# A change to a kernel

A Trainium2 kernel in Tile. Each change is traced through the code before it is run; then its result is given, and at the end why.

## The inputs

From the reference program:

~~~python
kernel_name = 'mk_seq_preln_d1_jaxref_r4_f49497'
_drawn_inputs = setup_inputs
def setup_inputs(seed: int=0):
    np.random.seed(seed)
    _w = jnp.asarray
    def _L0_attn_setup():
        import jax, jax.numpy as jnp
        import numpy as np
        D_MODEL = 512
        GN_EPS = 1e-05
        key = jax.random.key(seed)
        ks = jax.random.split(key, 6)
        B, T, D = (4, 512, D_MODEL)
        s = 1.0 / np.sqrt(D)
        return {'x': jax.random.normal(ks[0], (B, T, D), dtype=jnp.float32), 'Wr': jax.random.normal(ks[1], (D, D), dtype=jnp.float32) * s, 'Wk': jax.random.normal(ks[2], (D, D), dtype=jnp.float32) * s, 'Wv': jax.random.normal(ks[3], (D, D), dtype=jnp.float32) * s, 'Wo': jax.random.normal(ks[4], (D, D), dtype=jnp.float32) * s, 'decay': jnp.ones((D,), dtype=jnp.float32) * 0.99, 'gn_weight': jnp.ones((D,), dtype=jnp.float32), 'gn_bias': jnp.zeros((D,), dtype=jnp.float32)}
    _L0_attn_in = _L0_attn_setup()
    def _L0_ffn_setup():
        import jax, jax.numpy as jnp
        import numpy as np
        E = 64
        K = 4
        H = 512
        I = 384
        C = 64
        B, S = (1, 512)
        key = jax.random.key(seed)
        ks = jax.random.split(key, 8)
        sh = 1.0 / np.sqrt(H).astype(np.float32)
        si = 1.0 / np.sqrt(I).astype(np.float32)
        return {'x': jax.random.normal(ks[0], (B, S, H), jnp.float32), 'w_router': jax.random.normal(ks[1], (E, H), jnp.float32) * sh, 'w_gate': jax.random.normal(ks[2], (E, H, I), jnp.float32) * sh, 'w_up': jax.random.normal(ks[3], (E, H, I), jnp.float32) * sh, 'w_down': jax.random.normal(ks[4], (E, I, H), jnp.float32) * si, 'w_sh_gate': jax.random.normal(ks[5], (H, I), jnp.float32) * sh, 'w_sh_up': jax.random.normal(ks[6], (H, I), jnp.float32) * sh, 'w_sh_down': jax.random.normal(ks[7], (I, H), jnp.float32) * si}
    _L0_ffn_in = _L0_ffn_setup()
    _d = {'L0_attn_x': _L0_attn_in['x'], 'L0_attn_Wr': _L0_attn_in['Wr'], 'L0_attn_Wk': _L0_attn_in['Wk'], 'L0_attn_Wv': _L0_attn_in['Wv'], 'L0_attn_Wo': _L0_attn_in['Wo'], 'L0_attn_decay': _L0_attn_in['decay'], 'L0_attn_gn_weight': _L0_attn_in['gn_weight'], 'L0_attn_gn_bias': _L0_attn_in['gn_bias'], 'L0_ffn_w_router': _L0_ffn_in['w_router'], 'L0_ffn_w_gate': _L0_ffn_in['w_gate'], 'L0_ffn_w_up': _L0_ffn_in['w_up'], 'L0_ffn_w_down': _L0_ffn_in['w_down'], 'L0_ffn_w_sh_gate': _L0_ffn_in['w_sh_gate'], 'L0_ffn_w_sh_up': _L0_ffn_in['w_sh_up'], 'L0_ffn_w_sh_down': _L0_ffn_in['w_sh_down']}
    _x0 = _d['L0_attn_x']
    _d['L0_attn_x'] = jax.random.normal(jax.random.fold_in(jax.random.key(seed), 1), (2, 1024, 512), dtype=_x0.dtype)
    del _x0
    return _d
def setup_inputs(seed=0):
    import zlib
    import numpy as np
    out = dict(_drawn_inputs(seed))
    spreads = {'L0_attn_decay': (0.9900000095367432, 0.2),
     'L0_attn_gn_weight': (1.0, 0.2),
     'L0_attn_gn_bias': (0.0, 0.1)}
    factors = {}
    for name, (base, spread) in spreads.items():
        noise = np.random.default_rng([zlib.crc32(name.encode()), seed]).standard_normal(out[name].shape)
        drawn = base * np.exp(spread * noise) if base else spread * noise
        out[name] = jnp.asarray(drawn.astype(out[name].dtype))
    for name, factor in factors.items():
        out[name] = (out[name] * factor).astype(out[name].dtype)
    return out
~~~

## The kernel

This version passes the check below.

~~~python
import math
from contextlib import ExitStack
import concourse.bass as bass
import concourse.tile as tile
from concourse import mybir
from concourse.masks import make_identity, make_upper_triangular
from concourse._compat import with_exitstack
F32 = mybir.dt.float32
F32R = mybir.dt.float32r
BF16 = mybir.dt.bfloat16
I32 = mybir.dt.int32
U32 = mybir.dt.uint32
AF = mybir.ActivationFunctionType
ALU = mybir.AluOpType
AX = mybir.AxisListType
PSUM = bass.MemoryType.PSUM
DRAM = bass.MemoryType.DRAM
LN_EPS = 1e-5
GN_EPS = 1e-5
SCALE_MIN = 1e-10
DECAY_MIN = 1e-7
LN2_HI = 0.693359375
LN2_LO = math.log(2.0) - LN2_HI
EXP_TERMS = 10
P = 128
B, T = 2, 1024
N, D, E, I = B * T, 512, 64, 384
K = 4
C = 64
KC = D // P
IC = I // P
G = 512
NT = N // P
NG = N // G
TG = G // P
GB = T // G
TB = T // P
SPARE = C
NW = KC * P
@with_exitstack
def preln_decay_attn_moe_kernel(
    ctx: ExitStack,
    tc: tile.TileContext,
    x: bass.AP,
    w_kvr: bass.AP,
    woT: bass.AP,
    decay: bass.AP,
    gn_w: bass.AP,
    gn_b: bass.AP,
    w_routerT: bass.AP,
    w_gate: bass.AP,
    w_up: bass.AP,
    w_down: bass.AP,
    w_sh_gate: bass.AP,
    w_sh_up: bass.AP,
    w_sh_down: bass.AP,
    out: bass.AP,
):
    nc = tc.nc
    const = ctx.enter_context(tc.tile_pool(name="const", bufs=1))
    small = ctx.enter_context(tc.tile_pool(name="small", bufs=3))
    dram = ctx.enter_context(tc.tile_pool(name="dram", bufs=1, space=DRAM))
    ps_tr = ctx.enter_context(tc.tile_pool(name="ps_tr", bufs=2, space=PSUM))
    ps_mm = ctx.enter_context(tc.tile_pool(name="ps_mm", bufs=5, space=PSUM))
    ps_tab = ctx.enter_context(tc.tile_pool(name="ps_tab", bufs=1, space=PSUM))
    xn_d = dram.tile([N + SPARE, D], F32, name="xn_d")
    def mm_tile(name):
        return ps_mm.tile([P, 512], F32, tag="mm", name=name)
    def tr_tile(name):
        return ps_tr.tile([P, 4, P], F32, tag="tr", name=name)
    ident = const.tile([P, P], F32, name="ident")
    make_identity(nc, ident)
    eps = const.tile([P, 1], F32, name="eps")
    nc.vector.memset(eps, LN_EPS)
    neg_half = const.tile([P, 1], F32, name="neg_half")
    nc.vector.memset(neg_half, -0.5)
    before = const.tile([P, P], BF16, name="before")
    ones_bf = const.tile([P, P], BF16, name="ones_bf")
    mean_mat = const.tile([P, P], F32, name="mean_mat")
    iota_e = const.tile([P, E], F32, name="iota_e")
    iota_c = const.tile([P, 2, C], F32, name="iota_c")
    tok_1 = const.tile([P, NT], F32, name="tok_1")
    spare_1 = const.tile([P, 1], F32, name="spare_1")
    w_rt = const.tile([P, KC, E], F32, name="w_rt")
    zero = const.tile([P, 1], F32, name="zero")
    nc.vector.memset(zero, 0.0)
    dec = const.tile([P, KC], F32, name="dec")
    gw = const.tile([P, KC], F32, name="gw")
    gb = const.tile([P, KC], F32, name="gb")
    dd = const.tile([P, KC], F32, name="dd")
    xn2T = {}
    xn2pool0 = ctx.enter_context(tc.tile_pool(name="xn2pool0", bufs=1))
    for g in range(GB):
        xn2T[g] = xn2pool0.tile([P, KC, G], F32, tag=f"xn2T_{g}", name=f"xn2T_{g}")
    def row_rstd(var, name):
        ve = small.tile([P, 1], F32, name=f"{name}_ve")
        nc.vector.tensor_scalar(ve, var, LN_EPS, None, ALU.add)
        rstd = small.tile([P, 1], F32, name=f"{name}_rstd")
        nc.gpsimd.tensor_tensor(rstd, ve, neg_half, ALU.pow)
        return rstd
    def row_stats(xt):
        st = small.tile([P, 6], F32, name="ln_st")
        nc.vector.bn_stats(st, xt)
        mv = small.tile([P, 2], F32, name="ln_mv")
        nc.vector.bn_aggr(mv, st)
        return mv[:, 0:1], row_rstd(mv[:, 1:2], "ln")
    def row_norm(xt, dst, mean, rstd):
        nmr = small.tile([P, 1], F32, name="ln_nmr")
        nc.vector.tensor_scalar(nmr, mean, rstd, -1.0, ALU.mult, ALU.mult)
        nc.scalar.activation(dst, xt, AF.Identity, bias=nmr, scale=rstd)
    def mm3(ps, lh, ll, rh, rl, first, last):
        nc.tensor.matmul(ps, lh, rh, start=first, stop=False)
        nc.tensor.matmul(ps, lh, rl, start=False, stop=False)
        nc.tensor.matmul(ps, ll, rh, start=False, stop=last)
    late = tc.alloc_tile_pool(name="late", bufs=1, side="right")
    lio = tc.alloc_tile_pool(name="lio", bufs=2, side="right")
    otp = tc.alloc_tile_pool(name="otp", bufs=10, side="right")
    aw = tc.alloc_tile_pool(name="aw", bufs=1)
    xin = tc.alloc_tile_pool(name="xin", bufs=3)
    xntp = tc.alloc_tile_pool(name="xntp", bufs=2)
    atmp = tc.alloc_tile_pool(name="atmp", bufs=2)
    xts = {}
    X2BUFS = 4
    def load_x(t):
        xt = xin.tile([P, D], F32, tag="x", name=f"x_{t}")
        nc.sync.dma_start(xt, x[t * P : (t + 1) * P, :])
        xts[t] = xt
    w_hl = [aw.tile([P, 2, 3, NW], F32R, tag=f"w_{c}", name=f"w_hl_{c}") for c in range(KC)]
    stages = {}
    def load_w(c):
        kv = otp.tile([P, 2, NW], F32, tag="oT", name=f"stage_kv_{c}")
        nc.sync.dma_start(kv, w_kvr[c, :, 0:2, :])
        r = otp.tile([P, NW], F32, tag="oT", name=f"stage_r_{c}")
        nc.sync.dma_start(r, w_kvr[c, :, 2, :])
        stages[c] = (kv, r)
    def split_w(c, lo_engine):
        kv, r = stages[c]
        nc.scalar.copy(w_hl[c][:, 0, 0:2, :], kv)
        lo_engine.tensor_tensor(w_hl[c][:, 1, 0:2, :], kv, w_hl[c][:, 0, 0:2, :].bitcast(F32), ALU.subtract)
        nc.scalar.copy(w_hl[c][:, 0, 2, :], r)
        lo_engine.tensor_tensor(w_hl[c][:, 1, 2, :], r, w_hl[c][:, 0, 2, :].bitcast(F32), ALU.subtract)
    load_x(0)
    load_x(1)
    load_x(2)
    load_w(0)
    load_x(3)
    nc.gpsimd.dma_start(dec, decay)
    nc.gpsimd.dma_start(gw, gn_w)
    nc.gpsimd.dma_start(gb, gn_b)
    xnTs = {}
    ln1 = {}
    def norm_stats(t):
        ln1[t] = row_stats(xts[t])
    def norm_apply(t):
        row_norm(xts[t], xts[t], *ln1.pop(t))
    def norm_turn(t):
        g, i = divmod(t, TG)
        if i == 0:
            xnTs[g] = xntp.tile([P, 2, KC, G], F32R, tag="xnT", name=f"xnT_{g}")
        xt = xts.pop(t)
        tr = tr_tile("tr_a")
        for c in range(KC):
            nc.tensor.transpose(tr[:, c, :], xt[:, c * P : (c + 1) * P], ident)
        cols = slice(i * P, (i + 1) * P)
        nc.scalar.copy(xnTs[g][:, 0, :, cols], tr)
        nc.vector.tensor_tensor(
            xnTs[g][:, 1, :, cols], tr, xnTs[g][:, 0, :, cols].bitcast(F32), ALU.subtract
        )
    for t in range(TG):
        norm_stats(t)
        if t > 0:
            norm_apply(t - 1)
            norm_turn(t - 1)
        if t == 0:
            split_w(0, nc.gpsimd)
        if t == 1:
            load_x(TG)
        if t == 2:
            load_x(TG + 1)
    norm_apply(TG - 1)
    norm_turn(TG - 1)
    z = small.tile([P, KC], F32, name="z")
    nc.vector.tensor_scalar(z, dec, -1.0, 80.0, ALU.mult, ALU.min)
    nc.vector.tensor_scalar(z, z, -80.0, None, ALU.max)
    n_i = small.tile([P, KC], I32, name="n_i")
    nc.vector.tensor_scalar(n_i, z, 1.0 / math.log(2.0), None, ALU.mult)
    n_f = small.tile([P, KC], F32, name="n_f")
    nc.vector.tensor_copy(n_f, n_i)
    f = small.tile([P, KC], F32, name="f")
    nc.vector.scalar_tensor_tensor(f, n_f, -LN2_HI, z, ALU.mult, ALU.add)
    nc.vector.scalar_tensor_tensor(f, n_f, -LN2_LO, f, ALU.mult, ALU.add)
    pow2 = small.tile([P, KC], I32, name="pow2")
    nc.vector.tensor_scalar(pow2, n_f, 127.0, float(1 << 23), ALU.add, ALU.mult)
    nc.vector.tensor_scalar(dd, f, 1.0 / math.factorial(EXP_TERMS), None, ALU.mult)
    for i in range(EXP_TERMS - 1, 0, -1):
        nc.vector.scalar_tensor_tensor(dd, dd, 1.0 / math.factorial(i), f, ALU.add, ALU.mult)
    nc.vector.scalar_tensor_tensor(dd, dd, 1.0, pow2.bitcast(F32), ALU.add, ALU.mult)
    nc.vector.tensor_scalar(dd, dd, 1.0, None, ALU.add)
    nc.vector.reciprocal(dd, dd)
    nc.vector.tensor_scalar(dd, dd, DECAY_MIN, None, ALU.max)
    before_f = otp.tile([P, P], F32, tag="oT", name="before_f")
    make_upper_triangular(nc, before_f, val=1.0, diag=False)
    nc.vector.tensor_copy(before, before_f)
    nc.vector.memset(ones_bf, 1.0)
    nc.vector.memset(mean_mat, 1.0 / P)
    nc.gpsimd.iota(
        iota_e, [[1, E]], base=0, channel_multiplier=0, allow_small_or_imprecise_dtypes=True
    )
    any_iota = dict(allow_small_or_imprecise_dtypes=True)
    nc.gpsimd.iota(iota_c, [[0, 2], [1, C]], base=0, channel_multiplier=0, **any_iota)
    nc.gpsimd.iota(tok_1, [[P, NT]], base=1, channel_multiplier=1, **any_iota)
    for h in range(2):
        nc.gpsimd.iota(spare_1[h * C : (h + 1) * C, :], [[0, 1]], base=N + 1, channel_multiplier=1, **any_iota)
    carry = late.tile([P, B, KC], F32, name="carry")
    w_end = late.tile([P, KC], F32, name="w_end")
    stats = [late.tile([P, GB, KC, 6], F32, name=f"st_{b}") for b in range(B)]
    outTs = {}
    def state_mm(g, c):
        xnT = xnTs[g]
        ps = {}
        for n, name in enumerate("kvr"):
            ps[name] = mm_tile(f"ps_{name}")
            for kc in range(KC):
                ws = slice(kc * P, (kc + 1) * P)
                mm3(
                    ps[name],
                    w_hl[c][:, 0, n, ws],
                    w_hl[c][:, 1, n, ws],
                    xnT[:, 0, kc, :],
                    xnT[:, 1, kc, :],
                    kc == 0,
                    kc == KC - 1,
                )
        return ps
    def state_rest(g, c, ps):
        b, h = divmod(g, GB)
        dcol = dd[:, c : c + 1].to_broadcast([P, G])
        kv = atmp.tile([P, G], F32, name="kv")
        if h == 0:
            nc.vector.memset(kv[:, 0:1], 1.0 / SCALE_MIN)
            nc.vector.tensor_tensor_scan(
                kv[:, 1:], dcol[:, 1:], zero.to_broadcast([P, G - 1]), kv[:, 0:1], ALU.mult, ALU.add
            )
            if b == 0:
                nc.vector.tensor_copy(w_end[:, c : c + 1], kv[:, G - 1 : G])
        else:
            nc.vector.tensor_tensor_scan(
                kv, dcol, zero.to_broadcast([P, G]), w_end[:, c : c + 1], ALU.mult, ALU.add
            )
        nc.vector.scalar_tensor_tensor(kv, kv, 1.0, ps["k"], ALU.min, ALU.mult)
        nc.vector.tensor_tensor(kv, kv, ps["v"], ALU.mult)
        r = atmp.tile([P, G], F32, name="r")
        nc.scalar.activation(r, ps["r"], AF.Sigmoid)
        nc.vector.tensor_tensor_scan(
            kv,
            dcol,
            kv,
            0.0 if h == 0 else carry[:, b, c : c + 1],
            ALU.mult,
            ALU.add,
        )
        if h < GB - 1:
            nc.vector.tensor_copy(carry[:, b, c : c + 1], kv[:, G - 1 : G])
        nc.gpsimd.tensor_tensor(r, r, kv, ALU.mult)
        nc.vector.bn_stats(stats[b][:, h, c, :], r)
        oT = otp.tile([P, 2, G], F32R, tag="oT", name=f"oT_{g}_{c}")
        nc.scalar.copy(oT[:, 0, :], r)
        nc.gpsimd.tensor_tensor(oT[:, 1, :], r, oT[:, 0, :].bitcast(F32), ALU.subtract)
        outTs[g, c] = oT
    wo_hl = late.tile([P, 2, KC, D], F32R, name="wo_hl")
    row_b = late.tile([P, D], F32, name="row_b")
    row_w = late.tile([P, D], F32, name="row_w")
    ones_r = late.tile([P, P], F32R, name="ones_r")
    ones_f = late.tile([P, P], F32, name="ones_f")
    nc.vector.memset(ones_f, 1.0)
    nc.vector.tensor_copy(ones_r, ones_f)
    def load_wo(c):
        st = otp.tile([P, 2, D], F32, tag="oT", name=f"stage_o_{c}")
        nc.sync.dma_start(st[:, 0, :], woT[c * P : (c + 1) * P, :])
        return st
    def prepare_wo(c, st):
        gbc = small.tile([P, P], F32, name="gbc", bufs=1)
        nc.vector.tensor_scalar(gbc, ones_f, gb[:, c : c + 1], None, ALU.mult)
        nc.vector.tensor_scalar(st[:, 1, :], st[:, 0, :], gw[:, c : c + 1], None, ALU.mult)
        nc.scalar.copy(wo_hl[:, 0, c, :], st[:, 1, :])
        nc.gpsimd.tensor_tensor(
            wo_hl[:, 1, c, :], st[:, 1, :], wo_hl[:, 0, c, :].bitcast(F32), ALU.subtract
        )
        pb = mm_tile("ps_rb")
        nc.tensor.matmul(pb, gbc, st[:, 0, :], start=True, stop=True)
        if c == 0:
            nc.scalar.copy(row_b, pb)
        else:
            nc.vector.tensor_tensor(row_b, row_b, pb, ALU.add)
    def sum_wo():
        pw = mm_tile("ps_rw")
        for c in range(KC):
            for h in range(2):
                nc.tensor.matmul(
                    pw,
                    ones_r,
                    wo_hl[:, h, c, :],
                    start=(c == 0 and h == 0),
                    stop=(c == KC - 1 and h == 1),
                )
        nc.scalar.copy(row_w, pw)
    gn = {}
    def group_norm(b):
        mv = small.tile([P, 2], F32, name="gn_mv")
        nc.vector.bn_aggr(mv, stats[b].rearrange("p h c s -> p (h c s)"))
        ps = mm_tile("ps_gn")
        nc.tensor.matmul(ps[:, 0:1], mean_mat, mv[:, 0:1], start=True, stop=True)
        nmean = small.tile([P, 1], F32, name="gn_nmean")
        nc.vector.tensor_scalar(nmean, ps[:, 0:1], -1.0, None, ALU.mult)
        dm = small.tile([P, 1], F32, name="gn_dm")
        nc.vector.tensor_tensor(dm, mv[:, 0:1], nmean, ALU.add)
        dev = small.tile([P, 1], F32, name="gn_dev")
        nc.vector.scalar_tensor_tensor(dev, dm, dm, mv[:, 1:2], ALU.mult, ALU.add)
        ps = mm_tile("ps_gn")
        nc.tensor.matmul(ps[:, 0:1], mean_mat, dev, start=True, stop=True)
        rstd = row_rstd(ps[:, 0:1], f"gn{b}")
        nmr = small.tile([P, 1], F32, name="gn_nmr")
        nc.vector.tensor_tensor(nmr, nmean, rstd, ALU.mult)
        row = late.tile([P, D], F32, name=f"gn_row", bufs=1)
        nc.vector.scalar_tensor_tensor(row, row_w, nmr, row_b, ALU.mult, ALU.add)
        gn[b] = (rstd, row)
    runs = {-1: None}
    table = ps_tab.tile([P, 512], F32, name="table")
    tiles = {}
    def out_load(t):
        xt = lio.tile([P, D], F32, tag="x2", name=f"x2_{t}", bufs=X2BUFS)
        nc.sync.dma_start(xt, x[t * P : (t + 1) * P, :])
        tiles[t] = dict(xt=xt)
    def out_mm(t):
        g, i = divmod(t, TG)
        cols = slice(i * P, (i + 1) * P)
        po = mm_tile("ps_o")
        for c in range(KC):
            mm3(
                po,
                outTs[g, c][:, 0, cols],
                outTs[g, c][:, 1, cols],
                wo_hl[:, 0, c, :],
                wo_hl[:, 1, c, :],
                c == 0,
                c == KC - 1,
            )
        tiles[t]["po"] = po
    def out_stats(t):
        q = tiles[t]
        rstd, row = gn[t // TB]
        xt = q["xt"]
        nc.gpsimd.tensor_tensor(xt, xt, row, ALU.add)
        nc.vector.scalar_tensor_tensor(xt, q["po"], rstd, xt, ALU.mult, ALU.add)
        nc.sync.dma_start(out[t * P : (t + 1) * P, :], xt)
        q["ln"] = row_stats(xt)
    def out_norm(t):
        q = tiles[t]
        xn = lio.tile([P, D], F32, tag="xn", name=f"xn_{t}")
        row_norm(q["xt"], xn, *q["ln"])
        nc.sync.dma_start(xn_d[t * P : (t + 1) * P, :], xn)
        q["xn"] = xn
    def out_turn(t):
        q = tiles[t]
        g, i = divmod(t, TG)
        tr = tr_tile("tr_b")
        for c in range(KC):
            nc.tensor.transpose(tr[:, c, :], q["xn"][:, c * P : (c + 1) * P], ident)
        q["xT"] = xn2T[g][:, :, i * P : (i + 1) * P]
        nc.scalar.copy(q["xT"], tr)
    def route_top(t):
        q = tiles[t]
        pl = mm_tile("ps_l")
        for c in range(KC):
            nc.tensor.matmul(
                pl[:, :E], q["xT"][:, c, :], w_rt[:, c, :], start=(c == 0), stop=(c == KC - 1)
            )
        top = small.tile([P, 8], F32, name="top")
        nc.vector.max(top, pl[:, :E])
        idx = small.tile([P, 8], U32, name="idx")
        nc.vector.max_index(idx, top, pl[:, :E])
        idx_f = small.tile([P, K], F32, name="idx_f")
        nc.vector.tensor_copy(idx_f, idx[:, :K])
        hot = small.tile([P, K, E], BF16, name="hot")
        nc.vector.tensor_tensor(
            hot,
            iota_e.unsqueeze(1).to_broadcast([P, K, E]),
            idx_f.unsqueeze(2).to_broadcast([P, K, E]),
            ALU.is_equal,
        )
        mask = small.tile([P, E], BF16, name="mask")
        with nc.allow_low_precision(reason="sums of ones, at most K"):
            nc.vector.tensor_reduce(mask, hot.rearrange("p k e -> p e k"), AX.X, ALU.add)
        zt = small.tile([P, K], F32, name="sm_z")
        nc.vector.tensor_scalar(zt, top[:, :K], top[:, 0:1], None, ALU.subtract)
        s = small.tile([P, K], F32, name="sm_s")
        nc.scalar.activation(s, zt, AF.Sigmoid)
        if t < NT - 1:
            if t == 0:
                runs[t] = mask
            else:
                runs[t] = small.tile([P, E], BF16, name="run")
                nc.vector.tensor_tensor(runs[t], runs[t - 1], mask, ALU.add)
        q.update(hot=hot, mask=mask, s=s)
    def route_slots(t):
        q = tiles.pop(t)
        hot, s = q["hot"], q["s"]
        pr = mm_tile("ps_rank")
        nc.tensor.matmul(pr[:, :E], before, q["mask"], start=True, stop=(t == 0))
        if t > 0:
            nc.tensor.matmul(pr[:, :E], ones_bf, runs[t - 1], start=False, stop=True)
        w = small.tile([P, K], F32, name="sm_q")
        nc.vector.tensor_scalar(w, s, -1.0, 1.0, ALU.mult, ALU.add)
        nc.vector.reciprocal(w, w)
        nc.vector.tensor_tensor(w, s, w, ALU.mult)
        tot = small.tile([P, 1], F32, name="sm_tot")
        nc.vector.tensor_reduce(tot, w, AX.X, ALU.add)
        nc.vector.reciprocal(tot, tot)
        vals = small.tile([P, K, 3], F32R, name="vals")
        nc.vector.tensor_copy(vals[:, :, 0], tok_1[:, t : t + 1].to_broadcast([P, K]))
        nc.vector.tensor_scalar(w, w, tot, None, ALU.mult)
        nc.vector.tensor_copy(vals[:, :, 1], w)
        nc.vector.tensor_tensor(vals[:, :, 2], w, vals[:, :, 1].bitcast(F32), ALU.subtract)
        entry = lio.tile([P, K, 3, E], F32R, name="entry")
        nc.gpsimd.tensor_tensor(
            entry,
            hot.unsqueeze(2).to_broadcast([P, K, 3, E]),
            vals.bitcast(F32).unsqueeze(3).to_broadcast([P, K, 3, E]),
            ALU.mult,
        )
        places = small.tile([P, K, E], F32, name="places", bufs=1)
        nc.vector.tensor_tensor(places, hot, pr[:, :E].unsqueeze(1).to_broadcast([P, K, E]), ALU.mult)
        rank = small.tile([P, K], F32, name="rank")
        nc.vector.tensor_reduce(rank, places, AX.X, ALU.add)
        at_rank = lio.tile([P, K, P], F32R, name="at_rank")
        nc.vector.tensor_tensor(
            at_rank,
            iota_c.rearrange("p h c -> p (h c)").unsqueeze(1).to_broadcast([P, K, P]),
            rank.unsqueeze(2).to_broadcast([P, K, P]),
            ALU.is_equal,
        )
        for k in range(K):
            nc.tensor.matmul(
                table[:, : 3 * E],
                at_rank[:, k, :],
                entry[:, k].rearrange("p v e -> p (v e)"),
                start=(t == 0 and k == 0),
                stop=(t == NT - 1 and k == K - 1),
            )
    zrow = otp.tile([SPARE, D], F32, tag="oT", name="zrow")
    nc.gpsimd.memset(zrow, 0.0)
    nc.sync.dma_start(xn_d[N : N + SPARE, :], zrow)
    nc.sync.dma_start(out[N : N + SPARE, :], zrow)
    nc.sync.dma_start(w_rt, w_routerT.rearrange("(c p) e -> p c e", p=P))
    out_at = {}
    STEPS = NG * KC
    for t, step in enumerate((8, 8, 9, 9, 10, 11, 12, 13)):
        out_at[t] = step
    at = {}
    for t, step in out_at.items():
        for lag, fn in ((-1, out_load), (0, out_mm), (1, out_norm), (1, out_turn), (2, route_top), (3, route_slots)):
            at.setdefault(step + lag, []).append((lag, t, fn))
    stage_o = {}
    for s_ in range(STEPS):
        g, c = divmod(s_, KC)
        if s_ + 1 < KC:
            load_w(s_ + 1)
        if s_ + 6 < NT and s_ + 6 > TG:
            load_x(s_ + 6)
        if TG <= s_ + 5 < NT:
            norm_stats(s_ + 5)
            norm_apply(s_ + 5)
        if 3 <= s_ < 3 + KC:
            stage_o[s_ - 3] = load_wo(s_ - 3)
        ps = state_mm(g, c)
        now = sorted(at.get(s_, []), key=lambda q: (-q[0], q[1]))
        for lag, t, fn in now:
            if lag > 0:
                fn(t)
        if TG <= s_ + 4 < NT:
            norm_turn(s_ + 4)
        if s_ + 1 < KC:
            split_w(s_ + 1, nc.gpsimd)
        for lag, t, fn in now:
            if lag == 0:
                fn(t)
        state_rest(g, c, ps)
        if 4 <= s_ < 4 + KC:
            prepare_wo(s_ - 4, stage_o.pop(s_ - 4))
        if s_ == 8:
            sum_wo()
            group_norm(0)
        for lag, t, fn in now:
            if lag == 0:
                out_stats(t)
        for lag, t, fn in now:
            if lag < 0:
                fn(t)
        if s_ == STEPS - 1:
            for t in range(TB, TB + 3):
                out_load(t)
    atmp.release()
    xntp.release()
    xin.release()
    aw.release()
    keep = ctx.enter_context(tc.tile_pool(name="keep", bufs=1, reuse_waits="tile"))
    for g in range(GB, NG):
        xn2T[g] = keep.tile([P, KC, G], F32, tag=f"xn2T_{g}", name=f"xn2T_{g}")
    NBUF = 11
    ew = ctx.enter_context(tc.tile_pool(name="ew", bufs=NBUF, reuse_waits="tile"))
    SHW = KC * I
    loaded = {}
    def load(n, e):
        src, ch = ((w_gate, KC), (w_up, KC), (w_down, IC))[n]
        w = ew.tile([P, SHW], F32, tag="w", name=f"w{n}_{e}")
        nc.sync.dma_start(w, src[e].rearrange("(p c) i -> p (c i)", c=ch))
        loaded[n, e] = w.rearrange("p (c i) -> p c i", c=ch)
    NP = E // 2
    order = []
    for j in range(NP + 1):
        for n, jj in ((0, j), (1, j), (2, j - 1)):
            if 0 <= jj < NP:
                order += [(n, jj), (n, jj + NP)]
    n_loaded = 0
    def load_to(n):
        nonlocal n_loaded
        while n_loaded < min(n, len(order)):
            load(*order[n_loaded])
            n_loaded += 1
    load_to(NBUF)
    LAGS = ((out_mm, 0), (out_stats, 0), (out_norm, 1), (out_turn, 2), (route_top, 3), (route_slots, 4))
    for step in sorted(k for k in at if k >= STEPS):
        for lag, t, fn in at[step]:
            fn(t)
    for u in range(TB, NT + LAGS[-1][1]):
        if u + 3 < NT:
            out_load(u + 3)
        for fn, lag in (LAGS[0], *LAGS[:2:-1], LAGS[1], LAGS[2]):
            if TB <= u - lag < NT:
                fn(u - lag)
            if u == TB and fn is out_mm:
                group_norm(1)
    otp.release()
    lio.release()
    late.release()
    shw = tc.alloc_tile_pool(name="shw", bufs=1, side="right", reuse_waits="tile")
    sht = tc.alloc_tile_pool(name="sht", bufs=1, side="right", reuse_waits="tile")
    etmp = tc.alloc_tile_pool(name="etmp", bufs=2, side="right", reuse_waits="tile")
    wsh = [shw.tile([P, 2, SHW], F32R, name=f"wsh_{n}") for n in range(3)]
    def load_shared():
        for n, (src, ch) in enumerate(((w_sh_gate, KC), (w_sh_up, KC), (w_sh_down, IC))):
            st = ew.tile([P, SHW], F32, tag="w", name=f"stage_sh_{n}")
            nc.sync.dma_start(st.rearrange("p (c i) -> p c i", c=ch), src.rearrange("(c p) i -> p c i", p=P))
            nc.scalar.copy(wsh[n][:, 0, :], st)
            nc.vector.tensor_tensor(wsh[n][:, 1, :], st, wsh[n][:, 0, :].bitcast(F32), ALU.subtract)
    tok_s = const.tile([P, E], U32, name="tok_s")
    tok_g = const.tile([P, E // 2], U32, name="tok_g")
    w_g = const.tile([P, E // 2], F32, name="w_g")
    free = small.tile([P, E], F32, name="free")
    nc.vector.tensor_scalar(free, table[:, :E], 0.0, spare_1, ALU.is_equal, ALU.mult)
    nc.vector.scalar_tensor_tensor(tok_s, table[:, :E], -1.0, free, ALU.add, ALU.add)
    w_hi = small.tile([P, E], F32, name="w_hi")
    nc.vector.tensor_copy(w_hi, table[:, E : 2 * E])
    for h in range(2):
        rows, es = slice(h * C, (h + 1) * C), slice(h * (E // 2), (h + 1) * (E // 2))
        nc.vector.tensor_copy(tok_g[rows, :], tok_s[rows, es])
        nc.vector.tensor_tensor(
            w_g[rows, :], table[rows, 2 * E + h * (E // 2) : 2 * E + (h + 1) * (E // 2)], w_hi[rows, es], ALU.add
        )
    xhl = {}
    def shared_split(g):
        xhl[g] = sht.tile([P, 2, KC, G], F32R, tag="xhl", name=f"xhl_{g}")
        nc.scalar.copy(xhl[g][:, 0], xn2T[g])
        nc.vector.tensor_tensor(xhl[g][:, 1], xn2T[g], xhl[g][:, 0].bitcast(F32), ALU.subtract)
    def shared_hidden(g, ic, hT):
        pg, pu = mm_tile("ps_sg"), mm_tile("ps_su")
        for n, ps in ((0, pg), (1, pu)):
            for c in range(KC):
                cs = slice(c * I + ic * P, c * I + (ic + 1) * P)
                mm3(
                    ps,
                    wsh[n][:, 0, cs],
                    wsh[n][:, 1, cs],
                    xhl[g][:, 0, c, :],
                    xhl[g][:, 1, c, :],
                    c == 0,
                    c == KC - 1,
                )
        sg = etmp.tile([P, G], F32, name="sg", bufs=1)
        nc.scalar.activation(sg, pg, AF.Sigmoid)
        nc.vector.tensor_tensor(sg, sg, pg, ALU.mult)
        nc.vector.tensor_tensor(sg, sg, pu, ALU.mult)
        nc.scalar.copy(hT[:, 0, ic, :], sg)
        nc.vector.tensor_tensor(hT[:, 1, ic, :], sg, hT[:, 0, ic, :].bitcast(F32), ALU.subtract)
    def shared_down(g, i, hT):
        po = mm_tile("ps_so")
        cols = slice(i * P, (i + 1) * P)
        for ic in range(IC):
            ds = slice(ic * D, (ic + 1) * D)
            mm3(
                po,
                hT[:, 0, ic, cols],
                hT[:, 1, ic, cols],
                wsh[2][:, 0, ds],
                wsh[2][:, 1, ds],
                ic == 0,
                ic == IC - 1,
            )
        ysh = etmp.tile([P, D], F32, tag="y", name="ysh", bufs=3)
        nc.scalar.copy(ysh, po)
        t = g * TG + i
        nc.gpsimd.dma_start(out[t * P : (t + 1) * P, :], ysh, accum_op=ALU.add)
    def shared_units():
        for g in range(NG):
            hT = sht.tile([P, 2, IC, G], F32R, tag="sh_hT", name=f"sh_hT_{g}")
            shared_split(g)
            for ic in range(IC):
                yield shared_hidden(g, ic, hT)
            for i in range(TG):
                yield shared_down(g, i, hT)
    def gather_pair(j):
        xg = etmp.tile([P, D], F32, tag="xg", name=f"xg_{j}", bufs=3)
        nc.gpsimd.indirect_dma_start(
            out=xg,
            out_offset=None,
            in_=xn_d,
            in_offset=bass.IndirectOffsetOnAxis(ap=tok_g[:, j : j + 1], axis=0),
        )
        return xg
    pairs = {}
    def pair_turn(j):
        tr = tr_tile("tr_x")
        xg = xgs.pop(j)
        for c in range(KC):
            nc.tensor.transpose(tr[:, c, :], xg[:, c:D:KC], ident)
        xgT = etmp.tile([P, KC, P], F32, name="xgT")
        nc.vector.tensor_copy(xgT, tr)
        pairs[j] = dict(xgT=xgT)
    def pair_in(j, k):
        q = pairs[j]
        q[k] = mm_tile(f"ps_{k}")
        for c in range(KC):
            for h in range(2):
                half = slice(h * C, (h + 1) * C)
                nc.tensor.matmul(
                    q[k][half, :I],
                    q["xgT"][:, c, half],
                    loaded[k, j + h * NP][:, c, :],
                    start=(c == 0),
                    stop=(c == KC - 1),
                )
    def pair_act(j):
        q = pairs[j]
        hg = etmp.tile([P, I], F32, name="hg")
        nc.scalar.activation(hg, q[0][:, :I], AF.Sigmoid)
        nc.vector.tensor_tensor(hg, hg, q[0][:, :I], ALU.mult)
        nc.vector.tensor_tensor(hg, hg, q[1][:, :I], ALU.mult)
        q["hg"] = hg
    def pair_turn_h(j):
        q = pairs[j]
        tr = tr_tile("tr_h")
        for c in range(IC):
            nc.tensor.transpose(tr[:, c, :], q["hg"][:, c:I:IC], ident)
        hT = etmp.tile([P, IC, P], F32, name="hT")
        nc.scalar.copy(hT, tr[:, :IC, :])
        q["hT"] = hT
    def pair_out(j):
        q = pairs.pop(j)
        py = mm_tile("ps_y")
        for c in range(IC):
            for h in range(2):
                half = slice(h * C, (h + 1) * C)
                nc.tensor.matmul(
                    py[half, :],
                    q["hT"][:, c, half],
                    loaded[2, j + h * NP][:, c, :],
                    start=(c == 0),
                    stop=(c == IC - 1),
                )
        y = etmp.tile([P, D], F32, tag="y", name="y", bufs=3)
        nc.scalar.activation(y, py, AF.Copy, scale=w_g[:, j : j + 1])
        for h in range(2):
            nc.gpsimd.indirect_dma_start(
                out=out,
                out_offset=bass.IndirectOffsetOnAxis(ap=tok_s[:C, j + h * NP : j + h * NP + 1], axis=0),
                in_=y[h * C : (h + 1) * C, :],
                in_offset=None,
                compute_op=ALU.add,
            )
    units = shared_units()
    FIRST = 3
    xgs = {}
    for j in range(2):
        xgs[j] = gather_pair(j)
    pair_turn(0)
    used = 0
    for j in range(NP + 1):
        if j + 2 < NP:
            xgs[j + 2] = gather_pair(j + 2)
        for k in range(2):
            if j < NP:
                pair_in(j, k)
                used += 2
                load_to(used + NBUF)
        if j < NP:
            pair_act(j)
        if j + 1 < NP:
            pair_turn(j + 1)
        if j >= FIRST:
            next(units, None)
        if j > 0:
            pair_out(j - 1)
            used += 2
            load_to(used + NBUF)
        if j < NP:
            pair_turn_h(j)
        if j == FIRST - 1:
            load_shared()
    for _ in units:
        pass
    etmp.release()
    sht.release()
    shw.release()
def kernel(**inputs):
    import numpy as np
    import concourse.bacc as bacc
    from concourse.bass_utils import run_bass_kernel_spmd
    def get(name):
        return np.asarray(inputs[name])
    def by_partition(v):
        return v.reshape(-1, 128).T
    def by_chunk(w):
        return w.reshape(KC, P, KC, P).transpose(0, 3, 2, 1)
    x = get("L0_attn_x")
    arrays = {
        "x": x.reshape(-1, x.shape[-1]),
        "w_kvr": np.stack([by_chunk(get(f"L0_attn_W{n}")) for n in "kvr"], axis=2).reshape(KC, P, 3, KC * P),
        "woT": get("L0_attn_Wo").T,
        "decay": by_partition(get("L0_attn_decay")),
        "gn_w": by_partition(get("L0_attn_gn_weight")),
        "gn_b": by_partition(get("L0_attn_gn_bias")),
        "w_routerT": get("L0_ffn_w_router").T,
        "w_gate": get("L0_ffn_w_gate"),
        "w_up": get("L0_ffn_w_up"),
        "w_down": get("L0_ffn_w_down"),
        "w_sh_gate": get("L0_ffn_w_sh_gate"),
        "w_sh_up": get("L0_ffn_w_sh_up"),
        "w_sh_down": get("L0_ffn_w_sh_down"),
    }
    nc = bacc.Bacc("TRN2", target_bir_lowering=False, num_devices=1)
    feed, args = {}, {}
    for name, a in arrays.items():
        a = np.ascontiguousarray(a)
        feed[f"in_{name}"] = a
        args[name] = nc.dram_tensor(
            f"in_{name}", a.shape, mybir.dt.from_np(a.dtype), kind="ExternalInput"
        ).ap()
    args["out"] = nc.dram_tensor("out_0", (N + SPARE, D), F32, kind="ExternalOutput").ap()
    with tile.TileContext(nc, schedule_with_timeline_sim=True) as tc:
        preln_decay_attn_moe_kernel(tc, **args)
    r = run_bass_kernel_spmd(nc, [feed], core_ids=[0])
    return r.results[0]["out_0"][:N].reshape(x.shape)
~~~

## The check

Each version is built for the chip and then run in the instruction-level simulator with its race detector on. The run must end, and the outputs must be finite and agree with the reference within bounds. A version can fail by a data race, a semaphore race, a deadlock, NaN or inf, wrong values, a read of memory that it has not written, or a refusal by the build. The simulator fills memory that was never written with NaN and refuses most reads of bytes that still belong to an earlier tile. Tile gives a tile its slot at its first write; tiles of one tag take their slots in the order in which the code first writes them, while other ready work may be reordered; a deadlock over slots is found when the kernel is built.

## Change 1, to the kernel above

~~~diff
--- before.py
+++ after.py
@@ -756,7 +756,7 @@
             f"in_{name}", a.shape, mybir.dt.from_np(a.dtype), kind="ExternalInput"
         ).ap()
     args["out"] = nc.dram_tensor("out_0", (N + SPARE, D), F32, kind="ExternalOutput").ap()
-    with tile.TileContext(nc, schedule_with_timeline_sim=True) as tc:
+    with tile.TileContext(nc, linearize=True) as tc:
         preln_decay_attn_moe_kernel(tc, **args)
     r = run_bass_kernel_spmd(nc, [feed], core_ids=[0])
     return r.results[0]["out_0"][:N].reshape(x.shape)
~~~

### Trace

1. The diff has one hunk, in `kernel()`. `tile.TileContext(nc, schedule_with_timeline_sim=True)` becomes `tile.TileContext(nc, linearize=True)`. No tile, tag, `bufs` count, shape, index or operand changes. What changes is how the instruction list is ordered: by its name, the new option keeps the instructions in the order in which the code issues them. The previous setting let the scheduler pick ready work out of that order.

2. Do data dependencies suffer? They are derived from tile accesses, whatever order is chosen. The code writes each value before it reads it: `xts[t]` is filled in `load_x` before `norm_stats(t)`, `ones_r` is written before `sum_wo`, and `gn[0]` is set at step 8 before `out_stats(0)` in the same step. Constants such as `iota_e` and `w_rt` are written before the step loop. A strict order adds constraints and takes no wait away, so this leads to neither a race nor a read of unwritten bytes.

3. Slots are the other resource. A tile takes its slot at its first write, and a slot comes free only after the last accessor of the tile that held it. In a fixed code order, tile n + bufs of a tag can be written only if every access of tile n stands earlier in the code. The question is whether each tag satisfies this.

4. Tag "x" comes from `xin = tc.alloc_tile_pool(name="xin", bufs=3)`. The code issues `load_x(0)`, `load_x(1)`, `load_x(2)`, `load_w(0)`, `load_x(3)`. Each call writes its tile at once with `nc.sync.dma_start(xt, x[...])`.
   - x_0, x_1 and x_2 take slots 0, 1 and 2.
   - x_3 is a fourth tile and needs the slot of x_0.

5. Who frees x_0? Its readers are `norm_stats(0)` (`bn_stats`), `norm_apply(0)` (the in-place activation) and `norm_turn(0)` (four transposes). All of them sit in `for t in range(TG)`, after `load_x(3)`. `norm_turn(0)` is reached only in trip t = 1. In code order the DMA into x_3 waits for the release of x_0. That release waits for the transposes of trip 1, and those may not be placed until the DMA has been placed. This is a cycle.

6. Why did the old mode get through? With x_3 blocked on a slot, other ready work could go first: `norm_stats(0)`, `norm_apply(0)` and the transposes of x_0. Then x_3 took its slot. The kernel leaned on that freedom.

7. Does anything break the cycle at this point? `late`, `lio` and `otp` are other pools. `xin` has no other tag, and no `bufs=` override stands in `xin.tile([P, D], F32, tag="x", ...)`. No line pops or releases x_0 before `load_x(3)`. The cycle stands.

8. Tag "w" in `ew`, with NBUF = 11, is the next place. `order` holds items 0-3 for j = 0, 4-9 for j = 1, 10-15 for j = 2 and 16-21 for j = 3.
   - After trip j = 0, used = 4 and loaded = 15.
   - After trip j = 1, used = 10 and loaded = 21.
   - After trip j = 2, used = 16 and loaded = 27, so 27 - 16 = 11 tiles are live and every slot is held.
   - `load_shared()` then runs at `j == FIRST - 1` = 2 and writes `stage_sh_0` with the same tag. It needs the slot of item 16, (0, 3), which is read only by `pair_in(3, 0)` in the next trip.

   This is a second cycle of the same form.

9. The ordinary trips of that loop are sound in strict order. `pair_in(0, 0)` reads items 0 and 1 before `load_to(13)` writes items 11 and 12 into their slots, and `pair_out(0)` reads items 8 and 9 before `load_to(21)`. In `etmp`, xg_2 is the third tile of three slots; `pair_turn(1)` and `pair_turn(2)` then keep pace with the gathers.

10. Tag "xnT" with two slots also holds. xnT_2 is first written by `norm_turn(8)` at step 4, and the last reader of xnT_0 is `state_mm(0, 3)` at step 3.

11. Weighing: the change removes no wait and alters no value, so races, wrong values and NaN have no source in it. The two slot cycles are certain if code order is binding. The first met is x_3 waiting on x_0, near the head of the kernel. The build should find this when it allocates slots and stop with a deadlock. The remaining doubt is how strictly the option binds, since the Trainium skill does not say.

Verdict before the run: it deadlocks (chance of passing: 4 in 100).

### Result

The version deadlocked.

~~~text
DeadlockException: Deadlock detected!
Tile x_3_136 (needed by I-137, InstDMACopy from kernel.py::126) is waiting for a slot of tag 'x' of pool 'xin' (bufs=3); all of that tag's slots are held by x_0_126, x_1_128, x_2_130.
If the tiles on a line above must be live at the same time, raise bufs= for their tag or give some of them another tag.
  line 759, in kernel: with tile.TileContext(nc, linearize=True) as tc:
~~~

## Trying a fix

Steps 4 and 5 found it: x_3_136 asks at I-137 for a slot of 'x' (bufs=3) that x_0_126, x_1_128 and x_2_130 hold. Loads must follow the releasing transposes. Step 8 names the stage_sh_0 slip; out_load(12) repeats it, because x2_8 to x2_11 fill X2BUFS = 4.

~~~diff
--- before.py
+++ after.py
@@ -144,5 +144,4 @@
     load_x(2)
     load_w(0)
-    load_x(3)
     nc.gpsimd.dma_start(dec, decay)
     nc.gpsimd.dma_start(gw, gn_w)
@@ -174,8 +173,6 @@
         if t == 0:
             split_w(0, nc.gpsimd)
-        if t == 1:
-            load_x(TG)
-        if t == 2:
-            load_x(TG + 1)
+        if t > 0:
+            load_x(t + 2)
     norm_apply(TG - 1)
     norm_turn(TG - 1)
@@ -534,6 +531,4 @@
             fn(t)
     for u in range(TB, NT + LAGS[-1][1]):
-        if u + 3 < NT:
-            out_load(u + 3)
         for fn, lag in (LAGS[0], *LAGS[:2:-1], LAGS[1], LAGS[2]):
             if TB <= u - lag < NT:
@@ -541,4 +536,6 @@
             if u == TB and fn is out_mm:
                 group_norm(1)
+        if u + 3 < NT:
+            out_load(u + 3)
     otp.release()
     lio.release()
@@ -712,9 +709,9 @@
             pair_out(j - 1)
             used += 2
+            if j == FIRST - 1:
+                load_shared()
             load_to(used + NBUF)
         if j < NP:
             pair_turn_h(j)
-        if j == FIRST - 1:
-            load_shared()
     for _ in units:
         pass
~~~

Loads 3, 4 and 5 now follow norm_turn of tiles 0, 1 and 2. out_load(u + 3) follows out_norm(u - 1), leaving four x2 tiles. load_shared runs in the two slots that pair_out(1) frees, one stage at a time. No buffer grows, and linearize=True stays. By count, "oT" peaks at 9 of 10 and "mm" at 5 of 5. The remaining risk is a miscounted tag or a slot rule stricter than release order, so a pass is likely. Chance of passing: 88 in 100.

The patched version passed the check.

The pass confirms that the build no longer deadlocks and the outputs agree, with `linearize=True` kept; the patched version was not run on a chip. The patch cures the fault. It gives up prefetch distance: x_3 to x_5, and x2_11 to x2_15, are now issued later in the code, and `load_shared()` comes before the last refill of trip j = 2. No run tested the x2 and `load_shared` hunks alone; the code's count supports them.

## Why change 1 failed

With `linearize=True` the readers that would free a slot cannot be placed ahead of a blocked first write that stands earlier in the code. That a slot passes on only after the old tile's last access is the trace's rule; that the option binds code order comes from its name, and the runs bear it out. Before the change the scheduler could place x_0's ready readers before the blocked DMA.

On a chip. The build stops while the instructions are being ordered, so no program exists and nothing reaches a chip.

The trace in hindsight. Steps 4, 5 and 7 decided it, and they hold. The general rule in step 3 is too strong: a tile needs any free slot of its tag, not that of tile n. In `otp` (`bufs=10`), oT_1_0 at step 4 of the loop is ten tiles after oT_0_0, which `out_mm` reads only at steps 8 and 9, yet only six tiles are live before it (four oT and two stages), so a slot is free. For tag "x" all three holders are live, so the verdict stands.

Step 8 recounts rightly, but "w" is not the next place. Had x_3 been given a slot, `load_x(TG)` in trip t = 1 would have met x_1, x_2 and x_3 still live. Tag "x2" comes next: before the patch, `out_load(12)` stood at the head of trip u = 9, while x2_8 was last read by `out_norm(8)` at the end of that trip. So the "two slot cycles" of step 11 leave that one out. The build stopped at the first cycle, so no message shows the others; the patched version mends them all by moving lines, with no `bufs` raised.

The doubt in step 11, how strictly the option binds, is settled for the load of x_3. Step 6 inferred the earlier scheduler's moves, which no output prints.

To carry over. When a change makes Tile keep code order, walk each tag and check that, at each first write, fewer than `bufs` earlier tiles of the tag still have an access in that instruction or later in the code. Prefetches written ahead of the consumer that frees their slot are the first place to look.
